# A change to a kernel

A Trainium2 kernel in Tile for eight cores. Each change is traced through the code before it is run; then its result is given, and at the end why.

## The inputs

From the reference program:

~~~python
kernel_name = 'mk_adaln_d1_jaxref_r4_9f0040'
_drawn_inputs = setup_float32
def setup_float32(seed: int=0):
    np.random.seed(seed)
    _w = jnp.asarray
    def _L0_attn_setup():
        import jax, jax.numpy as jnp
        import numpy as np
        D_INNER = 256
        STATE = 16
        DT_RANK = 64
        def _combine(carry, nxt):
            a1, b1 = carry
            a2, b2 = nxt
            return (a1 * a2, a2 * b1 + b2)
        key = jax.random.key(0)
        k_u, k_x, k_dt, k_b = jax.random.split(key, 4)
        u = jax.random.normal(k_u, (2, 512, D_INNER), dtype=jnp.float32)
        A_log = jnp.broadcast_to(jnp.log(jnp.arange(1, STATE + 1, dtype=jnp.float32))[None, :], (D_INNER, STATE))
        W_x = jax.random.normal(k_x, (DT_RANK + 2 * STATE, D_INNER), dtype=jnp.float32) * 0.02
        W_dt = jax.random.normal(k_dt, (D_INNER, DT_RANK), dtype=jnp.float32) * 0.02
        dt_init = jnp.exp(jax.random.uniform(k_b, (D_INNER,), dtype=jnp.float32) * (np.log(0.1) - np.log(0.001)) + np.log(0.001))
        b_dt = dt_init + jnp.log(-jnp.expm1(-dt_init))
        D_param = jnp.ones((D_INNER,), dtype=jnp.float32)
        return {'u': u, 'A_log': A_log, 'W_x': W_x, 'W_dt': W_dt, 'b_dt': b_dt, 'D_param': D_param}
    _L0_attn_in = _L0_attn_setup()
    def _L0_ffn_setup():
        import jax, jax.numpy as jnp
        import numpy as np
        TOP_K = 2
        key = jax.random.key(0)
        k1, k2, k3 = jax.random.split(key, 3)
        B, S, H, E = (4, 512, 256, 8)
        hidden_states = jax.random.normal(k1, (B, S, H), dtype=jnp.float32)
        Wg = jax.random.normal(k2, (H, E), dtype=jnp.float32) * H ** (-0.5)
        We = jax.random.normal(k3, (E, H, H), dtype=jnp.float32) * H ** (-0.5)
        be = jnp.zeros((E, H), dtype=jnp.float32)
        return {'hidden_states': hidden_states, 'Wg': Wg, 'We': We, 'be': be}
    _L0_ffn_in = _L0_ffn_setup()
    _L0_c = _w((lambda *s: np.random.randn(*s).astype(np.float32) * 0.05)(8, 256))
    _L0_wmod = _w((lambda *s: np.random.randn(*s).astype(np.float32) * 0.05)(256, 6 * 256) * 256 ** (-0.5))
    _d = {'L0_attn_u': _L0_attn_in['u'], 'L0_attn_A_log': _L0_attn_in['A_log'], 'L0_attn_W_x': _L0_attn_in['W_x'], 'L0_attn_W_dt': _L0_attn_in['W_dt'], 'L0_attn_b_dt': _L0_attn_in['b_dt'], 'L0_attn_D_param': _L0_attn_in['D_param'], 'L0_ffn_Wg': _L0_ffn_in['Wg'], 'L0_ffn_We': _L0_ffn_in['We'], 'L0_ffn_be': _L0_ffn_in['be'], 'L0_c': _L0_c, 'L0_wmod': _L0_wmod}
    _x0 = _d['L0_attn_u']
    _d['L0_attn_u'] = jax.random.normal(jax.random.fold_in(jax.random.key(0), 1), (8, 1024, 256), dtype=_x0.dtype)
    del _x0
    return _d
def setup_float32(seed=0):
    import zlib
    import numpy as np
    out = dict(_drawn_inputs(seed))
    spreads = {'L0_attn_D_param': (1.0, 0.2), 'L0_ffn_be': (0.0, 0.448)}
    factors = {'L0_attn_A_log': 8.0, 'L0_attn_W_x': 5.976, 'L0_attn_W_dt': 8.0, 'L0_attn_b_dt': 7.774}
    for name, (base, spread) in spreads.items():
        noise = np.random.default_rng([zlib.crc32(name.encode()), seed]).standard_normal(out[name].shape)
        drawn = base * np.exp(spread * noise) if base else spread * noise
        out[name] = jnp.asarray(drawn.astype(out[name].dtype))
    for name, factor in factors.items():
        out[name] = (out[name] * factor).astype(out[name].dtype)
    return out
def setup_inputs():
    return {k: jnp.asarray(v).astype(jnp.bfloat16) for k, v in setup_float32(0).items()}
~~~

## The kernel

This version passes the check below.

~~~python
import concourse.bass as bass
import concourse.tile as tile
from concourse import mybir
F32 = mybir.dt.float32
BF = mybir.dt.bfloat16
A = mybir.ActivationFunctionType
O = mybir.AluOpType
PSUM = bass.MemoryType.PSUM
PT = mybir.EngineType
L, D, N, E = 1024, 256, 16, 8
NB = L // 128
CHUNKS = [(0, 128), (128, 256), (384, 256), (640, 256), (896, 128)]
G0 = 3
NA, NH, NCHT, NBDG, NPB, NPX = 8, 3, 5, 4, 3, 2
ZCH = (4,)
SENDS = [(0, 2), (2, 3), (3, 5)]
BOOST = 0.0
def input_shard_spec():
    return {
        "L0_attn_u": (("core_a", "core_b", "hbm"), None, None),
        "L0_c": (("core_a", "core_b", "hbm"), None),
    }
class Plan:
    def __init__(self):
        self.ops = []
        self.last_w = {}
        self.readers = {}
    def add(self, eng, dur, fn, r=(), w=(), lat=0.22, alt=None, boost=0.0):
        i = len(self.ops)
        deps = set()
        for key in r:
            if key in self.last_w:
                deps.add(self.last_w[key])
        for key in w:
            if key in self.last_w:
                deps.add(self.last_w[key])
            deps.update(self.readers.get(key, ()))
        for key in w:
            self.last_w[key] = i
            self.readers[key] = []
        for key in r:
            self.readers.setdefault(key, []).append(i)
        deps.discard(i)
        self.ops.append(dict(eng=eng, dur=dur, fn=fn, deps=deps, lat=lat, alt=alt, boost=boost))
        return i
    def schedule(self):
        ops = self.ops
        n = len(ops)
        succ = [[] for _ in range(n)]
        for i, o in enumerate(ops):
            for d in o["deps"]:
                succ[d].append(i)
        prio = [0.0] * n
        for i in range(n - 1, -1, -1):
            o = ops[i]
            prio[i] = o["dur"] + max((prio[s] + (o["lat"] if ops[s]["eng"] != o["eng"] else 0.08) for s in succ[i]),
                                     default=0.0)
        prio = [p + o["boost"] for p, o in zip(prio, ops)]
        left = [len(o["deps"]) for o in ops]
        ready = [0.0] * n
        free = {}
        avail = set(i for i in range(n) if left[i] == 0)
        order = []
        while avail:
            best = None
            first = {}
            for i in avail:
                for alt, e in ((0, ops[i]["eng"]), (1, ops[i]["alt"][0] if ops[i]["alt"] else None)):
                    if e is None:
                        continue
                    st = max(ready[i], free.get(e, 0.0))
                    if e not in first or st < first[e]:
                        first[e] = st
            e = min(first, key=lambda q: first[q])
            lim = first[e] + 0.03
            for i in avail:
                o = ops[i]
                if o["eng"] == e:
                    p, dur = prio[i], o["dur"]
                elif o["alt"] and o["alt"][0] == e:
                    p, dur = prio[i] + o["alt"][2], o["alt"][1]
                else:
                    continue
                st = max(ready[i], free.get(e, 0.0))
                if st <= lim and (best is None or p > best[0]):
                    best = (p, i, st, dur)
            _, i, st, dur = best
            avail.remove(i)
            fin = st + dur
            free[e] = fin
            order.append((st, i, e))
            for s in succ[i]:
                lat = ops[i]["lat"] if (ops[s]["eng"] != e or ops[i]["lat"] > 0.5) else 0.08
                ready[s] = max(ready[s], fin + lat)
                left[s] -= 1
                if left[s] == 0:
                    avail.add(s)
        return sorted(order)
def kernel(tc, ins, outs):
    nc = tc.nc
    out = outs[0]
    V, G, S, T = nc.vector, nc.gpsimd, nc.scalar, nc.tensor
    u_d = ins["L0_attn_u"]
    c_dram = nc.dram_tensor("c_scratch", [16, L], BF)
    SB = [(CHUNKS[a][0] // 128, (CHUNKS[b - 1][0] + CHUNKS[b - 1][1]) // 128) for a, b in SENDS]
    dst = [nc.dram_tensor(f"gdst{j}", [8 * 128, (b1 - b0) * D], BF) for j, (b0, b1) in enumerate(SB)]
    NC = len(CHUNKS)
    P = Plan()
    op = P.add
    with (
        tc.tile_pool(name="const", bufs=1) as cp,
        tc.tile_pool(name="psum", bufs=1, space=PSUM) as pp,
        tc.manual_schedule(engines={PT.PE, PT.Activation, PT.DVE, PT.Pool, PT.SP}),
    ):
        cache = {}
        def buf(name, slot, ver, shape, dt, pool=None):
            key = (name, slot, ver)
            if key not in cache:
                t_ = (pool or cp).tile(shape, dt, name=f"{name}{slot}", tag=f"{name}{slot}")
                cache[key] = t_
            return cache[key]
        def sb(shape, dt, name):
            t_ = cp.tile(shape, dt, name=name)
            return t_
        pver = {"pmm": 0}
        def psum(name, slot, ver, shape, dt):
            return buf(name, slot, ver, shape, dt, pp)
        ccol = sb([128, 2], BF, "ccol")
        x = sb([128, NB, D], BF, "x")
        wmod = sb([128, 2, 6 * D], BF, "wmod")
        wx = sb([96, D], BF, "wx")
        wdt = sb([128, 2, 64], BF, "wdt")
        bdt = sb([128, 2], BF, "bdt")
        alog = sb([128, 2, N], BF, "alog")
        dpar = sb([128, 2], BF, "dpar")
        wg = sb([128, 2, E], BF, "wg")
        we = sb([128, 2, E, D], BF, "we")
        be = sb([E, D], BF, "be")
        xv = u_d[0, :, :].rearrange("(c p) d -> p c d", p=128)
        wmv = ins["L0_wmod"][:, :].rearrange("(k p) m -> p k m", p=128)
        wev = ins["L0_ffn_We"][:, :, :].rearrange("e (k p) m -> k p e m", p=128)
        def load(eng, dst_, src, w, lat):
            q = nc.sync if eng == "SP" else S
            op(eng, 0.4 if eng == "SP" else 0.1, lambda: q.dma_start(dst_, src), w=[w], lat=lat)
        load("SP", ccol[:], ins["L0_c"][0, :].rearrange("(k p) -> p k", p=128), "ccol", 2.1)
        load("A", wmod[:, :, 0:768], wmv[:, :, 0:768], "wmodA", 4.2)
        load("SP", x[:, 0:G0], xv[:, 0:G0], "x0", 3.2)
        load("A", wdt[:], ins["L0_attn_W_dt"][:, :].rearrange("(k p) r -> p k r", p=128), "wdt", 4.5)
        load("SP", wx[:], ins["L0_attn_W_x"][:, :], "wx", 3.4)
        load("SP", bdt[:], ins["L0_attn_b_dt"][:].rearrange("(k p) -> p k", p=128), "bdt", 3.4)
        load("SP", alog[:], ins["L0_attn_A_log"][:, :].rearrange("(k p) n -> p k n", p=128), "alog", 3.4)
        load("SP", x[:, G0:NB], xv[:, G0:NB], "x1", 4.0)
        load("SP", dpar[:], ins["L0_attn_D_param"][:].rearrange("(k p) -> p k", p=128), "dpar", 4.0)
        load("SP", wmod[:, :, 768:1536], wmv[:, :, 768:1536], "wmodB", 5.0)
        load("SP", we[:, 0], wev[0], "we0", 5.5)
        load("SP", we[:, 1], wev[1], "we1", 6.5)
        load("SP", wg[:], ins["L0_ffn_Wg"][:, :].rearrange("(k p) e -> p k e", p=128), "wg", 6.5)
        load("SP", be[:], ins["L0_ffn_be"][:, :], "be", 6.5)
        ones = sb([128, 128], BF, "ones")
        ident = sb([128, 128], BF, "ident")
        mhalf = sb([128, NB], F32, "mhalf")
        euler = sb([128, 2], F32, "euler")
        warm = sb([128, 1], F32, "warm")
        asl = [sb([128, 1024], F32, f"as{i}") for i in range(NA)]
        op("V", 0.15, lambda: V.memset(ones[:], 1.0), w=["ones"])
        op("V", 0.05, lambda: V.memset(mhalf[:], -0.5), w=["mhalf"])
        op("V", 0.05, lambda: V.memset(euler[:], 2.718281828459045), w=["euler"])
        op("A", 1.5, lambda: S.activation(warm[:], mhalf[:, 0:1], A.Softplus), r=["mhalf"], w=["warm"])
        op("G", 0.3, lambda: G.affine_select(ident[:], ones[:], pattern=[[-1, 128]], compare_op=O.is_equal, fill=0.0,
                                             base=0, channel_multiplier=1), r=["ones"], w=["ident"])
        for i in range(NA):
            op("G", 0.08, lambda i=i: G.memset(asl[i][:, 0:1024:128], 0.0), w=[("a", i, 0), ("a", i, 1)])
        nct = sb([128, 2], F32, "nct")
        sig = sb([128, 2], F32, "sig")
        sil = sb([128, 2], F32, "sil")
        shl = sb([128, 2, 2], BF, "shl")
        op("V", 0.08, lambda: V.tensor_scalar(nct[:], ccol[:], -80.0, -1.0, op0=O.max, op1=O.mult), r=["ccol"], w=["nct"])
        op("G", 0.66, lambda: G.tensor_tensor(sig[:], euler[:], nct[:], op=O.pow), r=["nct", "euler"], w=["sig"])
        op("V", 0.08, lambda: V.tensor_scalar(sig[:], sig[:], 1.0, None, op0=O.add), r=["sig"], w=["sig"])
        op("V", 0.08, lambda: V.reciprocal(sig[:], sig[:]), r=["sig"], w=["sig"])
        op("V", 0.08, lambda: V.tensor_tensor(sil[:], sig[:], ccol[:], op=O.mult), r=["sig"], w=["sil"])
        op("V", 0.08, lambda: V.tensor_copy(shl[:, :, 0], sil[:]), r=["sil"], w=["shl"])
        op("V", 0.08, lambda: V.tensor_tensor(shl[:, :, 1], sil[:], shl[:, :, 0], op=O.subtract), r=["sil", "shl"], w=["shl"])
        mv = sb([128, NB, 2], F32, "mv")
        vpe = sb([128, NB], F32, "vpe")
        rs = sb([128, NB], F32, "rs")
        xh = sb([128, NB, D], BF, "xh")
        st8 = sb([128, NB, 6], F32, "st8")
        def ln(c0, c1, xk, g):
            for c in range(c0, c1):
                op("V", 0.34, lambda c=c: V.bn_stats(st8[:, c], x[:, c]), r=[xk], w=[("st", c)])
                op("V", 0.08, lambda c=c: V.bn_aggr(mv[:, c], st8[:, c]), r=[("st", c)], w=[("mv", c)])
            op("V", 0.08, lambda: V.tensor_scalar(vpe[:, c0:c1], mv[:, c0:c1, 1], 1e-5, None, op0=O.add),
               r=[("mv", c) for c in range(c0, c1)], w=[("vpe", g)])
            op("G", 0.5 + 0.1 * (c1 - c0), lambda: G.tensor_tensor(rs[:, c0:c1], vpe[:, c0:c1], mhalf[:, c0:c1], op=O.pow),
               r=[("vpe", g), "mhalf"], w=[("rs", g)])
            for c in range(c0, c1):
                op("V", 0.26, lambda c=c: V.tensor_scalar(xh[:, c], x[:, c], mv[:, c, 0:1], rs[:, c:c + 1],
                                                          op0=O.subtract, op1=O.mult),
                   r=[xk, ("mv", c), ("rs", g)], w=[("xh", c)])
        ln(0, G0, "x0", 0)
        mod = sb([128, 5, 2], F32, "mod")
        ca1 = sb([128, 2], F32, "ca1")
        cb1 = sb([128, 2], F32, "cb1")
        sa, sb_ = mod[:, 0], mod[:, 3]
        def new_pmm(shape, dt):
            pver["pmm"] += 1
            return psum("pmm", 0, pver["pmm"], shape, dt)
        R = {}
        def modpart(j0, j1, wkey, mk):
            def pe():
                pm = new_pmm([128, 10, 2], F32)
                R["pm"] = pm
                for j in range(j0, j1):
                    for k in range(2):
                        T.matmul(pm[:, j, :], lhsT=wmod[:, k, j * 128:(j + 1) * 128], rhs=shl[:, k, :],
                                 start=(k == 0), stop=(k == 1))
            op("T", 0.03 * (j1 - j0) * 2, pe, r=["shl", wkey], w=["pmm"])
            op("V", 0.1, lambda: V.tensor_reduce(mod[:].rearrange("p a b -> p (a b)")[:, j0:j1], R["pm"][:, j0:j1],
                                                 axis=mybir.AxisListType.X, op=O.add), r=["pmm"], w=[mk])
        wxT = sb([128, 2, 96], BF, "wxT")
        wdtT = sb([64, 2, 128], BF, "wdtT")
        bdtf = sb([128, 2], F32, "bdtf")
        uT = sb([128, 2, L], BF, "uT")
        dtrT = sb([96, L], BF, "dtrT")
        dt = sb([128, 2, L], F32, "dt")
        dtu = sb([128, 2, L], BF, "dtu")
        dtuT = sb([128, NB, D], BF, "dtuT")
        btok = sb([128, NB, N], BF, "btok")
        An = sb([128, 2, N], F32, "An")
        def tw1():
            pt = new_pmm([128, 2, 128], BF)
            R["tw"] = pt
            for k in range(2):
                T.transpose(pt[:, k, :96], wx[:, k * 128:(k + 1) * 128], ident[:96, :96])
        def tw2():
            pt = new_pmm([128, 2, 128], BF)
            R["tw"] = pt
            for k in range(2):
                T.transpose(pt[:64, k, :], wdt[:, k], ident[:])
        op("T", 0.2, tw1, r=["wx", "ident"], w=["pmm"])
        op("V", 0.17, lambda: V.tensor_copy(wxT[:], R["tw"][:, :, :96]), r=["pmm"], w=["wxT"])
        modpart(0, 6, "wmodA", "modA")
        op("V", 0.08, lambda: V.tensor_scalar(ca1[:], mod[:, 1], 1.0, None, op0=O.add), r=["modA"], w=["ca1"])
        op("T", 0.25, tw2, r=["wdt", "ident"], w=["pmm"])
        op("V", 0.2, lambda: V.tensor_copy(wdtT[:], R["tw"][:64]), r=["pmm"], w=["wdtT"])
        op("G", 0.13, lambda: G.tensor_copy(bdtf[:], bdt[:]), r=["bdt"], w=["bdtf"])
        pbi = [0]
        def new_pb():
            i = pbi[0]
            pbi[0] += 1
            return i % NPB, i
        def front(c0, c1, g):
            w = (c1 - c0) * 128
            sl = slice(c0 * 128, c1 * 128)
            for k in range(2):
                s, ver = new_pb()
                def tr(k=k, s=s, ver=ver):
                    pt = psum("pb", s, ver, [128, w], BF)
                    for c in range(c0, c1):
                        T.transpose(pt[:, (c - c0) * 128:(c - c0 + 1) * 128], xh[:, c, k * 128:(k + 1) * 128], ident[:])
                op("T", 0.11 * (c1 - c0), tr, r=[("xh", c) for c in range(c0, c1)] + ["ident"], w=[("pb", s)])
                op("A", 0.19 + w * 0.00083, lambda k=k, s=s, ver=ver: S.activation(
                    uT[:, k, sl], psum("pb", s, ver, None, None)[:], A.Identity, scale=ca1[:, k:k + 1],
                    bias=sa[:, k:k + 1]), r=[("pb", s), "ca1", "modA"], w=[("uT", g, k)])
            pieces = [(o, min(o + 512, c1 * 128)) for o in range(c0 * 128, c1 * 128, 512)]
            for pi, (a0, a1) in enumerate(pieces):
                s, ver = new_pb()
                def pj(s=s, ver=ver, a0=a0, a1=a1):
                    pd = psum("pb", s, ver, [96, 512], F32)
                    for k in range(2):
                        T.matmul(pd[:, :a1 - a0], lhsT=wxT[:, k], rhs=uT[:, k, a0:a1], start=(k == 0), stop=(k == 1))
                op("T", 0.0017 * (a1 - a0), pj, r=[("uT", g, 0), ("uT", g, 1), "wxT"], w=[("pb", s)])
                op("A", 0.1 + (a1 - a0) * 0.00083, lambda s=s, ver=ver, a0=a0, a1=a1: S.activation(
                    dtrT[:, a0:a1], psum("pb", s, ver, None, None)[:, :a1 - a0], A.Copy), r=[("pb", s)], w=[("dtrT", g, pi)])
                op("SP", 0.4, lambda a0=a0, a1=a1: nc.sync.dma_start(c_dram[:, a0:a1], dtrT[80:96, a0:a1]),
                   r=[("dtrT", g, pi)], w=[("cd", g, pi)], lat=2.2)
            s, ver = new_pb()
            def bt(s=s, ver=ver):
                pbt = psum("pb", s, ver, [128, 8, N], F32)
                for c in range(c0, c1):
                    for k in range(2):
                        T.matmul(pbt[:, c - c0], lhsT=uT[:, k, c * 128:(c + 1) * 128], rhs=wxT[:, k, 64:80],
                                 start=(k == 0), stop=(k == 1))
            op("T", 0.05 * (c1 - c0), bt, r=[("uT", g, 0), ("uT", g, 1), "wxT"], w=[("pb", s)])
            op("V", 0.13, lambda s=s, ver=ver: V.tensor_copy(btok[:, c0:c1], psum("pb", s, ver, None, None)[:, :c1 - c0]),
               r=[("pb", s)], w=[("btok", g)])
            sps = []
            for k in range(2):
                for pi, (a0, a1) in enumerate(pieces):
                    s, ver = new_pb()
                    def dm(s=s, ver=ver, a0=a0, a1=a1, k=k):
                        pt = psum("pb", s, ver, [128, 512], F32)
                        T.matmul(pt[:, :a1 - a0], lhsT=wdtT[:, k], rhs=dtrT[0:64, a0:a1], start=True, stop=True)
                    op("T", 0.00083 * (a1 - a0), dm, r=[("dtrT", g, pi), "wdtT"], w=[("pb", s)])
                    sps.append((s, ver, a0, a1, k))
            def sp(sel):
                for (s, ver, a0, a1, k) in sel:
                    S.activation(dt[:, k, a0:a1], psum("pb", s, ver, None, None)[:, :a1 - a0], A.Softplus,
                                 bias=bdtf[:, k:k + 1])
            if g == 0:
                for k in range(2):
                    sel = [q for q in sps if q[4] == k]
                    op("A", 0.1 + w * 0.00083, lambda sel=sel: sp(sel), r=[("pb", q[0]) for q in sel] + ["bdtf"],
                       w=[("dt", g, k)])
            else:
                op("A", 2.6 + 0.1 * len(sps) + 2 * w * 0.00083, lambda: sp(sps), r=[("pb", q[0]) for q in sps] + ["bdtf", "An"],
                   w=[("dt", g, 0), ("dt", g, 1)])
            for k in range(2):
                op("V", 0.07 + w * 0.00105, lambda k=k: V.tensor_tensor(dtu[:, k, sl], dt[:, k, sl], uT[:, k, sl], op=O.mult),
                   r=[("dt", g, k), ("uT", g, k)], w=[("dtu", g, k)])
            for (b0, b1) in [(q, min(q + 3, c1)) for q in range(c0, c1, 3)]:
                def tr2(b0=b0, b1=b1):
                    pt = new_pmm([128, b1 - b0, 2, 128], BF)
                    R["du"] = pt
                    for c in range(b0, b1):
                        for k in range(2):
                            T.transpose(pt[:, c - b0, k], dtu[:, k, c * 128:(c + 1) * 128], ident[:])
                op("T", 0.22 * (b1 - b0), tr2, r=[("dtu", g, 0), ("dtu", g, 1), "ident"], w=["pmm"])
                op("V", 0.08 + 0.14 * (b1 - b0), lambda b0=b0, b1=b1: V.tensor_copy(
                    dtuT[:, b0:b1], R["du"][:].rearrange("p c k d -> p c (k d)")),
                   r=["pmm"], w=[("dtuT", c) for c in range(b0, b1)])
        front(0, G0, 0)
        op("A", 1.4, lambda: S.activation(An[:], alog[:], A.Exp), r=["alog", ("dt", 0, 0), ("dt", 0, 1)], w=["An"])
        op("V", 0.08, lambda: V.tensor_scalar(An[:], An[:], -1.0, None, op0=O.mult), r=["An"], w=["An"])
        ga = sb([128, 2], F32, "ga")
        gq = sb([128, 2], F32, "gq")
        gd_ = sb([128, 2], F32, "gd_")
        gaD = sb([128, 2], F32, "gaD")
        dga = sb([128, 2, 128], BF, "dga")
        dgD = sb([128, 2, 128], BF, "dgD")
        def clampga():
            V.tensor_scalar(gq[:], mod[:, 2], -0.25, None, op0=O.min)
            V.scalar_tensor_tensor(gd_[:], mod[:, 2], 0.25, gq[:], op0=O.max, op1=O.subtract)
            V.scalar_tensor_tensor(gd_[:], mod[:, 2], 0.0, gd_[:], op0=O.is_ge, op1=O.mult)
            V.tensor_tensor(ga[:], gq[:], gd_[:], op=O.add)
            V.tensor_tensor(gaD[:], ga[:], dpar[:], op=O.mult)
        op("V", 0.7, clampga, r=["modA", "dpar"], w=["ga"])
        for k in range(2):
            op("G", 0.34, lambda k=k: G.tensor_scalar(dgD[:, k], ident[:], gaD[:, k:k + 1], 1.0, op0=O.mult, op1=O.mult),
               r=["ga", "ident"], w=["dgD"])
            op("G", 0.34, lambda k=k: G.tensor_scalar(dga[:, k], ident[:], ga[:, k:k + 1], 1.0, op0=O.mult, op1=O.mult),
               r=["ga", "ident"], w=["dga"])
        def grp(c):
            return 0 if c < G0 else 1
        asn, chn_, bdn, hn = [0], [0], [0], [0]
        hinfo = {}
        bslot = {}
        def mkbdg(c):
            s = bdn[0] % NBDG
            ver = bdn[0]
            bdn[0] += 1
            bslot[c] = (s, ver)
            def f():
                bdg = buf("bdg", s, ver, [128, N, 128], BF)
                G.affine_select(bdg[:], btok[:, c, :, None].to_broadcast([128, N, 128]),
                                pattern=[[0, N], [-1, 128]], compare_op=O.is_equal, fill=0.0,
                                base=0, channel_multiplier=1)
            op("G", 1.95, f, r=[("btok", grp(c))], w=[("bdg", s)])
        def ssm(j):
            t0, ch = CHUNKS[j]
            c0, nb = t0 // 128, ch // 128
            blocks = range(c0, c0 + nb)
            gs = sorted(set(grp(c) for c in blocks))
            npb = 512 // ch
            npt = 1024 // ch
            tsl = slice(t0, t0 + ch)
            for c in blocks:
                mkbdg(c)
            def crep_dma():
                crep = buf("crep", j % 2, j, [128, N * 256], BF)
                nc.sync.dma_start(crep[:, :N * ch].rearrange("p (n l) -> p n l", n=N),
                                  c_dram[:, tsl].unsqueeze(0).to_broadcast([128, N, ch]))
            op("SP", 0.4, crep_dma, r=[("cd", g, pi) for g in gs for pi in range(2)], w=[("crep", j % 2)],
               lat=2.2 + 0.0123 * ch)
            def accinit():
                acc = psum("acc", j % 2, j, [128, 2, D], F32)
                T.matmul(acc[:, :nb], lhsT=ident[:], rhs=x[:, c0:c0 + nb], start=True, stop=False, skip_group_check=True)
                for s in range(nb):
                    for k in range(2):
                        T.matmul(acc[:, s, k * 128:(k + 1) * 128], lhsT=uT[:, k, t0 + s * 128:t0 + (s + 1) * 128],
                                 rhs=dgD[:, k], start=False, stop=False, skip_group_check=True)
            op("T", 0.45 * nb, accinit, r=["x0", "x1", "dgD", "ident"] + [("uT", g, k) for g in gs for k in range(2)],
               w=[("acc", j % 2)])
            for k in range(2):
                hs = hn[0] % NH
                hver = hn[0]
                hn[0] += 1
                hinfo[(j, k)] = (hs, hver)
                nblk = N * ch // 512
                if j > 0:
                    ea = sb([128, N], F32, f"ea{j}{k}")
                    bf = sb([128, N], BF, f"bf{j}{k}")
                    ps, pver_ = hinfo[(j - 1, k)]
                    pch = CHUNKS[j - 1][1]
                    op("V", 0.07, lambda k=k, ea=ea: V.tensor_scalar(ea[:], An[:, k], dt[:, k, t0:t0 + 1], None, op0=O.mult),
                       r=["An", ("dt", grp(c0), k)], w=[("ea", j, k)])
                    op("A", 0.11, lambda ea=ea: S.activation(ea[:], ea[:], A.Exp), r=[("ea", j, k)], w=[("ea", j, k)])
                    def mkbf(ea=ea, bf=bf, ps=ps, pver_=pver_, pch=pch):
                        hp_ = buf("h", ps, pver_, None, None)[:, :N * pch].rearrange("p (n l) -> p n l", n=N)
                        V.tensor_tensor(bf[:], ea[:], hp_[:, :, pch - 1], op=O.mult)
                    op("V", 0.08, mkbf, r=[("ea", j, k)] + [("h", ps, q) for q in range(N * pch // 512)], w=[("bf", j, k)])
                for ti in range(N // npt):
                    an = asn[0] % NA
                    asn[0] += 1
                    if j == NC - 1:
                        op("G", 0.08, lambda an=an: G.memset(asl[an][:, 128:1024:256], 0.0),
                           w=[("a", an, 0), ("a", an, 1)])
                    for i in range(npt):
                        n = ti * npt + i
                        op("A", 0.187 + ch * 0.00083, lambda an=an, i=i, n=n, k=k: S.activation(
                            asl[an][:, i * ch + 1:(i + 1) * ch], dt[:, k, t0 + 1:t0 + ch], A.Exp, scale=An[:, k, n:n + 1]),
                           r=["An"] + [("dt", g, k) for g in gs], w=[("a", an, (i * ch) // 512)])
                    for b in range(2):
                        n0 = ti * npt + b * npb
                        s, ver = new_pb()
                        def mm(s=s, ver=ver, n0=n0, k=k):
                            pb = psum("pb", s, ver, [128, npb, ch], F32)
                            for q, c in enumerate(blocks):
                                bs, bver = bslot[c]
                                T.matmul(pb[:, :, q * 128:(q + 1) * 128], lhsT=dtuT[:, c, k * 128:(k + 1) * 128],
                                         rhs=buf("bdg", bs, bver, None, None)[:, n0:n0 + npb, :], start=True, stop=True,
                                         skip_group_check=True)
                                if j > 0 and q == 0:
                                    T.matmul(pb[:, :, 0], lhsT=ident[:], rhs=cache[("bf", j, k)][:, n0:n0 + npb],
                                             start=False, stop=True, skip_group_check=True)
                        if j > 0:
                            cache[("bf", j, k)] = bf
                        op("T", 0.46, mm, r=[("dtuT", c) for c in blocks] + [("bdg", bslot[c][0]) for c in blocks]
                           + ([("bf", j, k)] if j > 0 else []), w=[("pb", s)])
                        def sc(s=s, ver=ver, an=an, b=b, n0=n0, hs=hs, hver=hver):
                            h = buf("h", hs, hver, [128, N * 256], BF)
                            pb = psum("pb", s, ver, None, None)
                            V.tensor_tensor_scan(out=h[:, n0 * ch:(n0 + npb) * ch], data0=asl[an][:, b * 512:(b + 1) * 512],
                                                 data1=pb[:].rearrange("p n l -> p (n l)"), initial=0.0,
                                                 op0=O.mult, op1=O.add)
                        op("V", 1.12, sc, r=[("pb", s), ("a", an, b)], w=[("h", hs, 2 * ti + b)])
                    cs = chn_[0] % NCHT
                    cver = chn_[0]
                    chn_[0] += 1
                    def cm(eng, cs=cs, cver=cver, hs=hs, hver=hver, ti=ti):
                        cht = buf("cht", cs, cver, [128, 1024], BF)
                        h = buf("h", hs, hver, None, None)
                        crep = buf("crep", j % 2, j, None, None)
                        sl = slice(ti * 1024, (ti + 1) * 1024)
                        (V if eng == "V" else G).tensor_tensor(cht[:], h[:, sl], crep[:, sl], op=O.mult)
                    op("G", 2.07, cm, r=[("h", hs, 2 * ti), ("h", hs, 2 * ti + 1), ("crep", j % 2)], w=[("cht", cs)],
                       alt=("V", 0.62, -3.0))
                    def am(cs=cs, cver=cver, k=k, ti=ti):
                        cht = buf("cht", cs, cver, None, None)
                        acc = psum("acc", j % 2, j, None, None)
                        for i in range(npt):
                            for q in range(nb):
                                T.matmul(acc[:, q, k * 128:(k + 1) * 128],
                                         lhsT=cht[:, i * ch + q * 128:i * ch + (q + 1) * 128], rhs=dga[:, k],
                                         start=False, stop=(ti == N // npt - 1 and i == npt - 1), skip_group_check=True)
                    op("T", 0.85, am, r=[("cht", cs), "dga"], w=[("acc", j % 2)])
        srep = sb([128, 2, 2, 128], BF, "srep")
        gb = sb([128, D], BF, "gb")
        sbc = sb([128, 2, E, E], BF, "sbc")
        wes = sb([128, 2, E, D], BF, "wes")
        wgs = sb([128, 2, E], BF, "wgs")
        bes = sb([E, D], BF, "bes")
        lbrow = sb([1, E], BF, "lbrow")
        def prep():
            modpart(6, 10, "wmodB", "modB")
            op("V", 0.08, lambda: V.tensor_scalar(cb1[:], mod[:, 4], 1.0, None, op0=O.add), r=["modB"], w=["cb1"])
            for k in range(2):
                for i in range(2):
                    op("G", 0.34, lambda k=k, i=i: G.tensor_scalar(srep[:, k, i, :], ones[:], shl[:, k, i:i + 1], 1.0,
                                                                   op0=O.mult, op1=O.mult), r=["shl", "ones"], w=["srep"])
            def pgm():
                pg = new_pmm([128, D], F32)
                R["pg"] = pg
                for q in range(4):
                    T.matmul(pg[:], lhsT=srep[:, q // 2, q % 2, :], rhs=wmod[:, q // 2, 5 * D:6 * D],
                             start=(q == 0), stop=(q == 3))
            op("T", 0.85, pgm, r=["srep", "wmodB"], w=["pmm"])
            q_ = sb([128, D], F32, "q_")
            d_ = sb([128, D], F32, "d_")
            def cgb():
                V.tensor_scalar(q_[:], R["pg"][:], -0.25, None, op0=O.min)
                V.scalar_tensor_tensor(d_[:], R["pg"][:], 0.25, q_[:], op0=O.max, op1=O.subtract)
                V.scalar_tensor_tensor(d_[:], R["pg"][:], 0.0, d_[:], op0=O.is_ge, op1=O.mult)
                V.tensor_tensor(gb[:], q_[:], d_[:], op=O.add)
            op("V", 1.4, cgb, r=["pmm"], w=["gb"])
            for k in range(2):
                for i in range(2):
                    op("A", 1.04, lambda k=k, i=i: S.activation(wes[:, k, 4 * i:4 * i + 4], we[:, k, 4 * i:4 * i + 4],
                                                                A.Copy, scale=cb1[:, k:k + 1]),
                       r=["cb1", f"we{k}"], w=[("wes", k, i)])
                    op("V", 0.62, lambda k=k, i=i: V.tensor_tensor(
                        wes[:, k, 4 * i:4 * i + 4], wes[:, k, 4 * i:4 * i + 4],
                        gb[:, None, :].to_broadcast([128, 4, D]), op=O.mult), r=["gb", ("wes", k, i)], w=[("wes", k, i)])
            def mkw():
                G.memset(sbc[:], 0.0)
                for e in range(E):
                    G.tensor_copy(sbc[:, :, e, e], sb_)
                for k in range(2):
                    G.tensor_scalar(wgs[:, k], wg[:, k], cb1[:, k:k + 1], 1.0, op0=O.mult, op1=O.mult)
            op("G", 1.7, mkw, r=["modB", "cb1", "wg"], w=["sbc", "wgs"])
            def pb8m():
                pb8 = new_pmm([E, D], F32)
                R["pb8"] = pb8
                T.matmul(pb8[:], lhsT=ident[0:E, 0:E], rhs=be[:], start=True, stop=False)
                for e in range(E):
                    for k in range(2):
                        T.matmul(pb8[:], lhsT=sbc[:, k, e], rhs=we[:, k, e, :], start=False,
                                 stop=(e == E - 1 and k == 1))
            op("T", 3.5, pb8m, r=["sbc", "be", "we0", "we1", "ident"], w=["pmm"])
            op("V", 0.34, lambda: V.tensor_tensor(bes[:], R["pb8"][:], gb[0:E, :], op=O.mult), r=["pmm", "gb"], w=["bes"])
            def plbm():
                plb = new_pmm([1, E], F32)
                R["plb"] = plb
                for k in range(2):
                    T.matmul(plb[:], lhsT=sbc[:, k, 0, 0:1], rhs=wg[:, k, :], start=(k == 0), stop=(k == 1))
            op("T", 0.1, plbm, r=["sbc", "wg"], w=["pmm"])
            op("V", 0.1, lambda: V.tensor_copy(lbrow[:], R["plb"][:]), r=["pmm"], w=["lbrow"])
        osb = sb([128, NB, D], BF, "osb")
        pxi = [0]
        def new_px():
            i = pxi[0]
            pxi[0] += 1
            return i % NPX, i
        def ffn(j):
            t0, ch = CHUNKS[j]
            c0, nb = t0 // 128, ch // 128
            tail = j in ZCH
            s2 = j % 2
            AK = ("acc", s2)
            B = {}
            def tl(name, shape, dtp):
                B[name] = sb(shape, dtp, f"{name}_{j}")
                return B[name]
            def acc():
                return psum("acc", s2, j, None, None)
            st = tl("st", [128, 2, 6], F32)
            mv2 = tl("mv2", [128, 2, 2], F32)
            v2 = tl("v2", [128, 2], F32)
            r2 = tl("r2", [128, 2], F32)
            nm = tl("nm", [128, 2], F32)
            lg = tl("lg", [128, 2, 8], F32)
            top = tl("top", [128, 2, 8], F32)
            el = tl("el", [128, 2, 8], F32)
            gm = tl("gm", [128, 2, 8], F32)
            gs = tl("gs", [128, 2], F32)
            gmb = tl("gmb", [128, 2, 8], BF)
            def X(name, shape, dtp):
                return buf(name, s2, j, shape, dtp)
            def KK(name):
                return (name, j)
            def SK(name):
                return (name + "s", s2)
            def f0():
                for s in range(nb):
                    V.bn_stats(st[:, s], acc()[:, s])
                    V.bn_aggr(mv2[:, s], st[:, s])
                V.tensor_scalar(v2[:, :nb], mv2[:, :nb, 1], 1e-5, None, op0=O.add)
            op("V", 0.55 * nb + 0.1, f0, r=[AK], w=[KK("v2")])
            op("G", 0.45 + 0.1 * nb, lambda: G.tensor_tensor(r2[:, :nb], v2[:, :nb], mhalf[:, :nb], op=O.pow),
               r=[KK("v2")], w=[KK("r2")])
            if not tail:
                def fnm():
                    for s in range(nb):
                        G.tensor_scalar(nm[:, s:s + 1], mv2[:, s, 0:1], r2[:, s:s + 1], -1.0, op0=O.mult, op1=O.mult)
                op("G", 0.25 * nb, fnm, r=[KK("r2")], w=[KK("nm")])
            for s in range(nb):
                if tail:
                    op("V", 0.34, lambda s=s: V.tensor_scalar(
                        X("xh2", [128, 2, D], BF)[:, s], acc()[:, s], mv2[:, s, 0:1], r2[:, s:s + 1],
                        op0=O.subtract, op1=O.mult), r=[AK, KK("r2")], w=[SK("xh2")])
                else:
                    op("A", 0.4, lambda s=s: S.activation(
                        X("xh2", [128, 2, D], BF)[:, s], acc()[:, s], A.Identity, scale=r2[:, s:s + 1],
                        bias=nm[:, s:s + 1]), r=[AK, KK("nm")], w=[SK("xh2")])
            def ftr():
                pt = new_pmm([128, 2, 2, 128], BF)
                R["pt"] = pt
                for s in range(nb):
                    for k in range(2):
                        T.transpose(pt[:, s, k], X("xh2", None, None)[:, s, k * 128:(k + 1) * 128], ident[:])
            op("T", 0.22 * nb, ftr, r=[SK("xh2")], w=["pmm"])
            op("A", 0.09 + 0.22 * nb, lambda: S.activation(X("xT", [128, 2, 2, 128], BF)[:, :nb], R["pt"][:, :nb], A.Copy),
               r=["pmm"], w=[SK("xT")])
            def flg():
                pl = new_pmm([128, 2, E], F32)
                R["pl"] = pl
                xT = X("xT", None, None)
                for s in range(nb):
                    for k in range(2):
                        T.matmul(pl[:, s], lhsT=xT[:, s, k], rhs=wgs[:, k], start=(k == 0), stop=False)
                    T.matmul(pl[:, s], lhsT=ones[0:1, :], rhs=lbrow[:], start=False, stop=True)
            op("T", 0.15 * nb, flg, r=[SK("xT"), "wgs", "lbrow"], w=["pmm"])
            def fsm():
                V.tensor_copy(lg[:, :nb], R["pl"][:, :nb])
                for s in range(nb):
                    V.max(top[:, s], lg[:, s])
                V.tensor_tensor(el[:, :nb], lg[:, :nb], top[:, :nb, 0:1].to_broadcast([128, nb, 8]), op=O.subtract)
            op("V", 0.3 + 0.12 * nb, fsm, r=["pmm"], w=[KK("el")])
            op("A", 0.11, lambda: S.activation(el[:, :nb], el[:, :nb], A.Exp), r=[KK("el")], w=[KK("ee")])
            def fgm():
                for s in range(nb):
                    V.scalar_tensor_tensor(gm[:, s], lg[:, s], top[:, s, 1:2], el[:, s], op0=O.is_ge,
                                           op1=O.mult, accum_out=gs[:, s:s + 1])
                V.reciprocal(gs[:, :nb], gs[:, :nb])
                V.tensor_tensor(gmb[:, :nb], gm[:, :nb], gs[:, :nb, None].to_broadcast([128, nb, 8]), op=O.mult)
                if tail:
                    V.tensor_tensor(gm[:, :nb], gm[:, :nb], gs[:, :nb, None].to_broadcast([128, nb, 8]), op=O.mult)
            op("V", 0.35 + 0.15 * nb, fgm, r=[KK("ee")], w=[KK("gmb")])
            def fgt():
                pgt = new_pmm([E, 2, 128], BF)
                R["pgt"] = pgt
                for s in range(nb):
                    T.transpose(pgt[:, s], gmb[:, s], ident[:])
            op("T", 0.1 * nb, fgt, r=[KK("gmb")], w=["pmm"])
            op("A", 0.09 + 0.1 * nb, lambda: S.activation(X("gT", [E, 2, 128], BF)[:, :nb], R["pgt"][:, :nb], A.Copy),
               r=["pmm"], w=[SK("gT")])
            if tail:
                def fb():
                    for s in range(nb):
                        T.matmul(acc()[:, s], lhsT=X("gT", None, None)[:, s], rhs=bes[:], start=False, stop=True,
                                 skip_group_check=True)
                op("T", 0.22 * nb, fb, r=[SK("gT"), "bes"], w=[AK])
                ys = [sb([128, nb, D], F32, f"ysum{i}_{j}") for i in range(2)]
                op("A", 0.06 + 0.21 * nb, lambda: S.activation(ys[1][:], acc()[:, :nb], A.Copy), r=[AK],
                   w=[("ys", j, s) for s in range(nb)])
                for s in range(nb):
                    for q in range(4):
                        xs, xv_ = new_px()
                        def fz(q=q, s=s, xs=xs, xv_=xv_):
                            z = psum("px", xs, xv_, [128, 2, D], F32)
                            xT = X("xT", None, None)
                            for k in range(2):
                                T.matmul(z[:], lhsT=xT[:, s, k], rhs=wes[:, k, 2 * q:2 * q + 2], start=(k == 0),
                                         stop=(k == 1))
                        op("T", 0.86, fz, r=[SK("xT")] + [("wes", k, q // 2) for k in range(2)], w=[("px", xs)])
                        for e in (2 * q, 2 * q + 1):
                            def fst(e=e, s=s, xs=xs, xv_=xv_):
                                nxt = osb[:, c0 + s] if e == E - 1 else ys[e % 2][:, s]
                                V.scalar_tensor_tensor(nxt, psum("px", xs, xv_, None, None)[:, e % 2], gm[:, s, e:e + 1],
                                                       ys[(e + 1) % 2][:, s], op0=O.mult, op1=O.add)
                            op("V", 0.4, fst, r=[("ys", j, s), ("px", xs), KK("gmb")],
                               w=[("ys", j, s)] + ([("osb", c0 + s)] if e == E - 1 else []))
            else:
                for s in range(nb):
                    gk = ("gd", (2 * j + s) % 3)
                    gslot = (2 * j + s) % 3
                    def fgd(s=s, gslot=gslot):
                        gd = buf("gd", gslot, (j, s), [128, E, 128], BF)
                        G.affine_select(gd[:], gmb[:, s, :, None].to_broadcast([128, E, 128]),
                                        pattern=[[0, E], [-1, 128]], compare_op=O.is_equal, fill=0.0, base=0,
                                        channel_multiplier=1)
                    op("G", 1.05, fgd, r=[KK("gmb")], w=[gk])
                    def fb(s=s):
                        T.matmul(acc()[:, s], lhsT=X("gT", None, None)[:, s], rhs=bes[:], start=False, stop=False,
                                 skip_group_check=True)
                    op("T", 0.22, fb, r=[SK("gT"), "bes"], w=[AK])
                    xslot = (2 * j + s) % 2
                    for k in range(2):
                        for i in range(2):
                            xs, xv_ = new_px()
                            def fpx(s=s, k=k, i=i, gslot=gslot, xs=xs, xv_=xv_):
                                px = psum("px", xs, xv_, [128, 4, 128], F32)
                                gd = buf("gd", gslot, (j, s), None, None)
                                T.matmul(px[:], lhsT=X("xh2", None, None)[:, s, k * 128:(k + 1) * 128],
                                         rhs=gd[:, 4 * i:4 * i + 4], start=True, stop=True)
                            op("T", 0.43, fpx, r=[SK("xh2"), gk], w=[("px", xs)])
                            def fev(s=s, k=k, i=i, xslot=xslot, xs=xs, xv_=xv_):
                                xg = buf("xg", xslot, (j, s), [128, 2, E, 128], BF)
                                S.activation(xg[:, k, 4 * i:4 * i + 4], psum("px", xs, xv_, None, None)[:], A.Copy)
                            op("A", 0.48, fev, r=[("px", xs)], w=[("xg", xslot, k, i)])
                    for k in range(2):
                        for i in range(2):
                            def f6(s=s, k=k, i=i, xslot=xslot):
                                xg = buf("xg", xslot, (j, s), None, None)
                                for e in range(4 * i, 4 * i + 4):
                                    T.matmul(acc()[:, s], lhsT=xg[:, k, e, :], rhs=wes[:, k, e, :], start=False,
                                             stop=(k == 1 and e == E - 1), skip_group_check=True)
                            op("T", 0.86, f6, r=[("xg", xslot, k, i), ("wes", k, i)], w=[AK])
                op("A", 0.07 + 0.21 * nb, lambda: S.activation(osb[:, c0:c0 + nb], acc()[:, :nb], A.Copy),
                   r=[AK], w=[("osb", c0 + s) for s in range(nb)])
        def sends(si):
            b0, b1 = SB[si]
            def send():
                with tc.collective(replica_groups=[list(range(8))], shared_outs=[dst[si][:, :]], sems=1) as cc:
                    (recv,) = cc.sems
                    inc = cc.remote_dma_broadcast_einops(
                        dst[si][:, :], osb[:, b0:b1].rearrange("p c d -> p (c d)"), remote_sem=recv,
                        repeat="R p f -> S (R p) f")
                    cc.wait_inc(recv, inc, acquire=[dst[si][:, :]])
            op("G", 0.2, send, r=[("osb", c) for c in range(b0, b1)], w=[("dst", si), "coll"], lat=5.0)
            def store(c):
                nc.sync.dma_start(out[:, c * 128:(c + 1) * 128, :],
                                  dst[si][:, (c - b0) * D:(c - b0 + 1) * D].rearrange("(r p) d -> r p d", r=8))
            for c in range(b0, b1):
                op("SP", 0.4, lambda c=c: store(c), r=[("dst", si)], w=[("out", c)], lat=4.0)
        ssm(0)
        ln(G0, NB, "x1", 1)
        front(G0, NB, 1)
        prep()
        for j in range(1, NC):
            ssm(j)
            ffn(j - 1)
            for si, (a, b) in enumerate(SENDS):
                if b == j:
                    sends(si)
        ffn(NC - 1)
        sends(len(SENDS) - 1)
        for (_, i, e) in P.schedule():
            o = P.ops[i]
            if o["alt"]:
                o["fn"](e)
            else:
                o["fn"]()
~~~

## The check

Each version is built for the chip and then run in the instruction-level simulator with its race detector on. The run must end, and the outputs must be finite and agree with the reference within bounds. A version can fail by a data race, a semaphore race, a deadlock, NaN or inf, wrong values, a read of memory that it has not written, or a refusal by the build. The simulator fills memory that was never written with NaN and refuses most reads of bytes that still belong to an earlier tile. Tile gives a tile its slot at its first write; tiles of one tag take their slots in the order in which the code first writes them, while other ready work may be reordered; a deadlock over slots is found when the kernel is built. The race detector takes semaphore waits and drains, with what follows from them, as order. Queue order serves between TensorE's matmuls and transposes, except in the row-tile case below; on another engine it does not order a compute instruction's write after an earlier compute instruction's read, whatever the distance. It also counts as data races, when nothing orders them, two engines on one PSUM bank and 32-partition quadrant, reads included; two matmuls from different row tiles of one tiling mode into one bank and quadrant; and two Pool instructions in which different Q7 cores both read or both write the same 16 partitions, the cores being counted from each operand's start partition. A wait on an engine's compute instruction covers its earlier compute instructions. Most reads of SBUF or PSUM bytes last written under another tensor's name are refused, padding included.

## Change 1, to the kernel above

~~~diff
--- before.py
+++ after.py
@@ -9,12 +9,13 @@
 PT = mybir.EngineType
 L, D, N, E = 1024, 256, 16, 8
 NB = L // 128
-CHUNKS = [(0, 128), (128, 256), (384, 256), (640, 256), (896, 128)]
-G0 = 3
+CHUNKS = [(0, 256), (256, 256), (512, 256), (768, 256)]
+G0 = 4
 NA, NH, NCHT, NBDG, NPB, NPX = 8, 3, 5, 4, 3, 2
-ZCH = (4,)
-SENDS = [(0, 2), (2, 3), (3, 5)]
-BOOST = 0.0
+ZCH = (3,)
+SENDS = [(0, 2), (2, 3), (3, 4)]
+BOOST = {'f0T': -9.2, 'f2': -12.5, 'f2V': 17.6, 'g1T': -11.4, 's1G': -9.0, 'send': 24.5, 'ln1': -31.0, 'prepT': 10.0, 's3T': 24.3, 's2V': -4.1, 'f0V': -2.7, 'f0': -1.2, 's0': 11.9, 'f3G': 21.0, 'prepV': 7.4, 'f1V': 39.8, 'f0G': 8.0, 's3A': -28.8, 'f3T': -11.8, 's2A': -19.4, 'prepA': 13.9, 's2': 3.3, 'f3': -4.2, 's1A': 7.1, 's0T': 27.2, 's2G': -43.1, 's2T': 1.8, 's3': 0.5, 'f3A': -22.8, 'f1G': -2.4, 's1T': 12.6, 'f0A': 14.0, 's1V': -2.1}
+ALT = {0: 20, 3: 0, 2: -20, 1: 2}
 def input_shard_spec():
     return {
         "L0_attn_u": (("core_a", "core_b", "hbm"), None, None),
@@ -24,9 +25,11 @@
     def __init__(self):
         self.ops = []
         self.last_w = {}
+        self.cls = ""
         self.readers = {}
     def add(self, eng, dur, fn, r=(), w=(), lat=0.22, alt=None, boost=0.0):
         i = len(self.ops)
+        boost += BOOST.get(self.cls, 0.0) + BOOST.get(self.cls + eng, 0.0)
         deps = set()
         for key in r:
             if key in self.last_w:
@@ -251,6 +254,7 @@
             pbi[0] += 1
             return i % NPB, i
         def front(c0, c1, g):
+            P.cls = f"g{g}"
             w = (c1 - c0) * 128
             sl = slice(c0 * 128, c1 * 128)
             for k in range(2):
@@ -358,6 +362,7 @@
                                 base=0, channel_multiplier=1)
             op("G", 1.95, f, r=[("btok", grp(c))], w=[("bdg", s)])
         def ssm(j):
+            P.cls = f"s{j}"
             t0, ch = CHUNKS[j]
             c0, nb = t0 // 128, ch // 128
             blocks = range(c0, c0 + nb)
@@ -438,14 +443,14 @@
                     cs = chn_[0] % NCHT
                     cver = chn_[0]
                     chn_[0] += 1
-                    def cm(eng, cs=cs, cver=cver, hs=hs, hver=hver, ti=ti):
+                    def cm(eng="V", cs=cs, cver=cver, hs=hs, hver=hver, ti=ti):
                         cht = buf("cht", cs, cver, [128, 1024], BF)
                         h = buf("h", hs, hver, None, None)
                         crep = buf("crep", j % 2, j, None, None)
                         sl = slice(ti * 1024, (ti + 1) * 1024)
                         (V if eng == "V" else G).tensor_tensor(cht[:], h[:, sl], crep[:, sl], op=O.mult)
-                    op("G", 2.07, cm, r=[("h", hs, 2 * ti), ("h", hs, 2 * ti + 1), ("crep", j % 2)], w=[("cht", cs)],
-                       alt=("V", 0.62, -3.0))
+                    op(*(("V", 0.62) if (j == NC - 1 and k == 1 and ti == N // npt - 1) else ("G", 2.07)), cm, r=[("h", hs, 2 * ti), ("h", hs, 2 * ti + 1), ("crep", j % 2)], w=[("cht", cs)],
+                       alt=None if (j == NC - 1 and k == 1 and ti == N // npt - 1) else ("V", 0.62, ALT.get(j, -3.0)))
                     def am(cs=cs, cver=cver, k=k, ti=ti):
                         cht = buf("cht", cs, cver, None, None)
                         acc = psum("acc", j % 2, j, None, None)
@@ -463,6 +468,7 @@
         bes = sb([E, D], BF, "bes")
         lbrow = sb([1, E], BF, "lbrow")
         def prep():
+            P.cls = "prep"
             modpart(6, 10, "wmodB", "modB")
             op("V", 0.08, lambda: V.tensor_scalar(cb1[:], mod[:, 4], 1.0, None, op0=O.add), r=["modB"], w=["cb1"])
             for k in range(2):
@@ -523,6 +529,7 @@
             pxi[0] += 1
             return i % NPX, i
         def ffn(j):
+            P.cls = f"f{j}"
             t0, ch = CHUNKS[j]
             c0, nb = t0 // 128, ch // 128
             tail = j in ZCH
@@ -666,20 +673,21 @@
                                          rhs=gd[:, 4 * i:4 * i + 4], start=True, stop=True)
                             op("T", 0.43, fpx, r=[SK("xh2"), gk], w=[("px", xs)])
                             def fev(s=s, k=k, i=i, xslot=xslot, xs=xs, xv_=xv_):
-                                xg = buf("xg", xslot, (j, s), [128, 2, E, 128], BF)
-                                S.activation(xg[:, k, 4 * i:4 * i + 4], psum("px", xs, xv_, None, None)[:], A.Copy)
+                                xg = buf("xg", 4 * xslot + 2 * k + i, (j, s), [128, 4, 128], BF)
+                                S.activation(xg[:], psum("px", xs, xv_, None, None)[:], A.Copy)
                             op("A", 0.48, fev, r=[("px", xs)], w=[("xg", xslot, k, i)])
                     for k in range(2):
                         for i in range(2):
                             def f6(s=s, k=k, i=i, xslot=xslot):
-                                xg = buf("xg", xslot, (j, s), None, None)
+                                xg = buf("xg", 4 * xslot + 2 * k + i, (j, s), None, None)
                                 for e in range(4 * i, 4 * i + 4):
-                                    T.matmul(acc()[:, s], lhsT=xg[:, k, e, :], rhs=wes[:, k, e, :], start=False,
+                                    T.matmul(acc()[:, s], lhsT=xg[:, e - 4 * i, :], rhs=wes[:, k, e, :], start=False,
                                              stop=(k == 1 and e == E - 1), skip_group_check=True)
                             op("T", 0.86, f6, r=[("xg", xslot, k, i), ("wes", k, i)], w=[AK])
                 op("A", 0.07 + 0.21 * nb, lambda: S.activation(osb[:, c0:c0 + nb], acc()[:, :nb], A.Copy),
                    r=[AK], w=[("osb", c0 + s) for s in range(nb)])
         def sends(si):
+            P.cls = "send"
             b0, b1 = SB[si]
             def send():
                 with tc.collective(replica_groups=[list(range(8))], shared_outs=[dst[si][:, :]], sems=1) as cc:
@@ -695,6 +703,7 @@
             for c in range(b0, b1):
                 op("SP", 0.4, lambda c=c: store(c), r=[("dst", si)], w=[("out", c)], lat=4.0)
         ssm(0)
+        P.cls = "ln1"
         ln(G0, NB, "x1", 1)
         front(G0, NB, 1)
         prep()
~~~

### Trace

1. Hunks in the diff's order.
- Constants: four 256-wide chunks, `G0 = 4`, `ZCH = (3,)`, new `SENDS`, `BOOST` as a dict, new `ALT`. They touch `x`, `rs`, `pb`, `acc`, `h`, `asl` and `dst` indices.
- `Plan`: `self.cls`, and `boost +=` from the dict.
- `P.cls = ...` in `front`, `ssm`, `prep`, `ffn`, `sends`, and before `ln(G0, NB, ...)`.
- `cm`: default `eng="V"`; the very last one is fixed on VectorE; `alt` weight from `ALT`.
- `xg`: one [128, 2, E, 128] tile per `xslot` becomes four [128, 4, 128] tiles.

2. Geometry of groups. `front(0, 4, 0)`: `w` = 512, so `tr` uses [128, 512] BF, 1024 B. `pieces` is one, (0, 512). `pj` and `dm` fill 512 F32 columns, exactly 2 KiB. `front(4, 8, 1)` is the same with (512, 1024). `bt` indexes `c - c0` 0..3 of 8. `sps` has two entries, fewer than `NPB` = 3. `tr2` ranges are (0,3),(3,4) and (4,7),(7,8): 1536 B and 512 B of `pmm`. All of `btok`, `dtuT`, `uT` and `dt` are covered for blocks 0..7. `x` is loaded as 0:4 and 4:8, and `ln` uses the same bounds. Every bank holds its tile.

3. Does `crep_dma` see its inputs? Its reads are `("cd", g, pi)` for pi 0 and 1. Key pi = 1 now has no writer; `if key in self.last_w` skips it. Chunks 0 and 1 lie in group 0, chunks 2 and 3 in group 1, so no chunk straddles. The order is kept.

4. The scan. `ch` = 256: `npb` = 2, `npt` = 4, four `ti`, eight `asl` buffers for one chunk. At j = 0, `asl` columns 256 and 768 must be zero, and 0 and 512, where a scan starts from `initial=0.0`, must be written. The initial memset writes 0:1024:128, and the exponentials write `i*256+1` to `(i+1)*256`, leaving those four columns alone.
At j = NC-1 = 3 the branch `G.memset(asl[an][:, 128:1024:256], 0.0)` still runs, though the chunk is 256 wide. Would it zero decays in the middle? Its columns 128, 384, 640, 896 are then inside the range of the four exponentials. Memset and exponentials both name `("a", an, ...)` in `w`, and the memset is added first, so `deps` puts the exponentials after it. The columns are overwritten before the scan reads `("a", an, b)`. The memset is wasted work, not a fault.

5. The `mm` bank. For q = 0: `start=True` on columns 0:128 of each n, then the carry matmul with `start=False` on column 0. Then q = 1 with `start=True` on columns 128:256. The Trainium skill's page on PSUM says a `first_mm` clears the bits of the whole bank but not data; nothing accumulates after q = 1's start, so the sums stay. `mkbf` reads `hp_[:, :, 255]` and all 8 `("h", ps, q)` keys, N*256//512 = 8. `acc` is [128, 2, 256] F32, one bank; `accinit` starts it whole once.

6. `h` slots: version 0 (0,0) slot 0, 3 (1,1) slot 0, 4 (2,0) slot 1, 7 (3,1) slot 1. The plan's keys are per half-tile, so `sc` of version 7, q = 0, waits in the plan only for `cm` of (2,0), ti = 0. Tile's slot needs every reader of version 4 done. Could a `cm` of (2,0), ti = 3, come later on VectorE and close a cycle? Between the last scan of (2,0) and the first of (3,1) stand, in code order, the scans of (2,1) and (3,0): 16 x 1.12 = about 18 µs on VectorE. The four `cm` of (2,0) take 4 x 2.07 = 8.3 µs on Pool; they are numbers 16 to 19 and need `cht` slots freed by `am` 11 to 14 of chunk 1. They do not wait for `acc` of chunk 2. `s2G` = -43.1 lowers them behind other ready Pool work (the chunk 3 `bdg`, 3.9 µs, and `gd` of ffn(1), 2.1 µs), which still fits in 18 µs. A late one on Pool would only delay VectorE unless Pool stood behind a VectorE result. With `ALT[2]` = -20, VectorE takes one only when nothing better is ready. The full greedy schedule cannot be run by hand, so a remnant of doubt stays here.

7. For j = 0 the alternate gets +20, so VectorE takes these products early, releasing `h` slots 0 and 1 sooner. For j = 1, version 2 and 3 readers precede version 5 and 6 by the same 16-scan distance. Same margin as step 6.

8. Boosts. `prio` is used only to choose among `avail`, and an operation enters `avail` when `left` is 0. So `BOOST` cannot break a dependency. `pmm` is a single key: every new writer waits for the previous reader, so `R["du"]`, `R["pt"]` and the rest stay paired. `self.cls` is set in `__init__` before the first `add`. Names such as `g0T` missing from the dict return 0.0.

9. The forced product. `op(*("V", 0.62), cm, r=..., w=..., alt=None)` fills `eng`, `dur`, `fn`. The emission loop calls `o["fn"]()` without an engine, and `eng="V"` supplies it. It reads SBUF `h` and `crep`, both from partition 0, and writes `cht`; legal.

10. `xg`. Slot `4*xslot + 2*k + i` is 0..7, 1024 B each, 8 KiB in total as before. For s = 1, k = 1, i = 0 it is 6, in both `fev` and `f6`. `f6` with e = 4..7 and i = 1 uses `e - 4*i` = 0..3. `fev` writes the full tile before `f6` through `("xg", xslot, k, i)`, and the next version's `fev` waits for the old `f6` on the same key. Tile and plan key now have the same extent, so no half-released tile is possible.

11. The tail with `nb` = 2. `ys` are [128, 2, 256] F32, +2 KiB in total. `fb` runs s = 0, 1 into `acc`, then ScalarE copies both rows to `ys[1]`. For s = 0, e = 0: output `ys[0]`, input `ys[1]`; e = 1 the reverse; e = 7 reads `ys[0]` and writes `osb[:, 6]`; s = 1 writes `osb[:, 7]`. `px` is 2 x 256 F32, one bank, and both readers precede its reuse by key. `gm` is normalised for both rows. Space: the large tiles sum to about 184 KiB and the small ones add a few, well below 208.

12. `SB` becomes (0,4), (4,6), (6,8). At j = 2, `ffn(1)` precedes `sends(0)`; at j = 3, `ffn(2)` precedes `sends(1)`; the final call sends `osb[:, 6:8]`. `dst` widths 1024, 512, 512 match the stores, and the eight blocks are stored once each.

13. Weighing. No wrong index, uncovered byte or unordered pair was found. The riskiest new access is the split `xg`, closed by `w=[("xg", xslot, k, i)]` against the same key in `f6`. The remaining danger is a slot cycle on `h` under the shifted priorities, which the 18 µs distance makes unlikely. The forecast is a pass, with deadlock as the alternative.

Verdict before the run: it passes the check (chance of passing: 83 in 100).

### Result

The version passed the check.

## Why change 1 passed

A near version deadlocked:

~~~text
concourse.bass_interp.DeadlockException: Deadlock detected!
Tile px0_1278 (needed by I-1279, InstMatmult from kernel.py::672) is waiting for a slot of tag 'px0' (without tag= or offset=, a tile's tag is its name) of pool 'psum' (bufs=1); all of that tag's slots are held by px0_1251.
Tile xg1_1258 (needed by I-1259, InstActivation from kernel.py::677) is waiting for a slot of tag 'xg1' (without tag= or offset=, a tile's tag is its name) of pool 'const' (bufs=1); all of that tag's slots are held by xg1_1105.
If the tiles on a line above must be live at the same time, raise bufs= for their tag or give some of them another tag.
[cut]
~~~

From that version to this one:

~~~diff
--- before.py
+++ after.py
@@ -674,13 +674,13 @@
                             op("T", 0.43, fpx, r=[SK("xh2"), gk], w=[("px", xs)])
                             def fev(s=s, k=k, i=i, xslot=xslot, xs=xs, xv_=xv_):
-                                xg = buf("xg", xslot, (j, s), [128, 2, E, 128], BF)
-                                S.activation(xg[:, k, 4 * i:4 * i + 4], psum("px", xs, xv_, None, None)[:], A.Copy)
+                                xg = buf("xg", 4 * xslot + 2 * k + i, (j, s), [128, 4, 128], BF)
+                                S.activation(xg[:], psum("px", xs, xv_, None, None)[:], A.Copy)
                             op("A", 0.48, fev, r=[("px", xs)], w=[("xg", xslot, k, i)])
                     for k in range(2):
                         for i in range(2):
                             def f6(s=s, k=k, i=i, xslot=xslot):
-                                xg = buf("xg", xslot, (j, s), None, None)
+                                xg = buf("xg", 4 * xslot + 2 * k + i, (j, s), None, None)
                                 for e in range(4 * i, 4 * i + 4):
-                                    T.matmul(acc()[:, s], lhsT=xg[:, k, e, :], rhs=wes[:, k, e, :], start=False,
+                                    T.matmul(acc()[:, s], lhsT=xg[:, e - 4 * i, :], rhs=wes[:, k, e, :], start=False,
                                              stop=(k == 1 and e == E - 1), skip_group_check=True)
                             op("T", 0.86, f6, r=[("xg", xslot, k, i), ("wes", k, i)], w=[AK])
~~~

The near version broke at the gathered buffer `xg`, whose reuse two trackers order. `Plan` orders reuse by the key `("xg", xslot, k, i)`, one per quarter. Tile releases a slot only when the whole tile has had its last reader.

In the near version one `[128, 2, E, 128]` tile served all four quarters. By key, a new `fev` for one quarter needs only the old `f6` of that quarter. Its first write, however, opens a new tile, which needs every old `f6` done. That edge is missing from `Plan`, so under the boosted priorities `schedule` may put the write ahead of the remaining old `f6`.

The message fits. `xg1_1258`, for activation I-1259, waits for `xg1_1105`; `px0_1278`, for matmul I-1279, waits for `px0_1251`. The reader freeing `px0_1251` is likely a `fev` at or behind I-1259 on ScalarE, and the `f6` freeing `xg1_1105` likely stand behind I-1279 on TensorE. The message is cut and names neither.

Here `4 * xslot + 2 * k + i` gives each quarter its own tag, so key and tile match and the plan holds the slot edge. The deciding rule is Tile's slot at first write, with the keys in the code. The kernel before the change had the shared tile too; its order, with other chunks and no boosts, met no such cycle, since it passed the check.

On a chip. No chip run of this version is shown, and a pass in the simulator leaves that open.

The trace in hindsight. Step 10 decided it: it matched the key's extent with the tile's and concluded that "no half-released tile is possible", which is what the near version lacked. It did not derive the cycle between ScalarE and TensorE.

Step 6 is false in saying that the scan of version 7 "waits in the plan only for `cm` of (2,0), ti = 0". `mkbf` of (3,0) reads all eight `("h", ps, q)` keys of version 4, so the scan waits for it as well. Nor are the keys "per half-tile": each covers 512 of the 4096 columns of `h`, one eighth of the tile. Steps 6 and 7 rested on estimated durations for `h`, whose whole tile still carries eight part-tile keys; the build settles that this order has no cycle there. The recounted numbers hold: 16 scans, 8.28 µs for four products, 8 KiB of `xg`, about 184 KiB of large tiles.

To carry over. When priorities of a hand-made schedule change, compare the extent of each dependency key with the extent of the tile behind it: a key covering only part of a tile leaves the slot's release out of the plan.
